# A change to a kernel

A Trainium2 kernel in raw Bass. Each change is traced through the code before it is run; then its result is given, and at the end why.

## The inputs

From the reference program:

~~~python
kernel_name = 'mk_xattn_ffn_d1_seqx_r4_1a51a3'
~~~

The reference program's inputs, by name, type and shape:

~~~text
x: float32 [4, 512, 512]
ctx_2048: float32 [4, 512, 512]
L0_xattn_Wh: float32 [4, 128, 128]
L0_xattn_wg_w: float32 [512, 512]
L0_xattn_wo_w: float32 [512, 512]
L0_xattn_gn_gamma: float32 [512]
L0_xattn_gn_beta: float32 [512]
L0_ffn_Wg: float32 [16, 512]
L0_ffn_W1: float32 [16, 352, 512]
L0_ffn_W3: float32 [16, 352, 512]
L0_ffn_W2: float32 [16, 512, 352]
L0_ffn_Ws1: float32 [704, 512]
L0_ffn_Ws3: float32 [704, 512]
L0_ffn_Ws2: float32 [512, 704]
~~~

## The kernel

This version passes the check below. Parts that the changes do not touch are left out, as marked.

~~~python
from contextlib import ExitStack
import concourse.bass as bass
from concourse import mybir
ALU = mybir.AluOpType
ACT = mybir.ActivationFunctionType
F32 = mybir.dt.float32
F32R = mybir.dt.float32r
BF16 = mybir.dt.bfloat16
I32 = mybir.dt.int32
U32 = mybir.dt.uint32
AX = mybir.AxisListType.X
P = 128
B, S, D = 4, 512, 512
H, HD = 4, 128
KT = D // P
ST = S // P
Q = 32
NQ = P // Q
TOK = B * S
NT = TOK // P
E, G, TOPG, TOPK = 16, 4, 2, 4
EG = E // G
INTER = 352
IC = 3
N_SHARED = 2
XR = 4
XG = 4
GR = 4
NW = E + N_SHARED
W13 = KT * 2 * INTER
WCOL = W13 + IC * D
NR = TOK * TOPK // P + E
NRP = NR + 4
PIECE = 2 * WCOL // NT
LN_EPS, GN_EPS = 1e-5, 1e-3
SENTINEL = -9.0
LAG, PACE = 3, 5
C_ID, C_UP, C_ONE = 0, 128, 256
C_IOTA, C_CAP, C_LT, C_LG, C_TILE, C_KDEC = 384, 400, 416, 672, 688, 768
C_EPS = 784
C_ALL = 786
HC_W, HC_WT = TOK, TOK + HD
HCOL = TOK + 2 * HD
AT_OFF = [0, 512, 896, 1152]
AT_COL = 1280
def pipeline(eng, tiles, parts, ramp=2, ring=2, each_pass=None):
    most = max(a for a, _ in parts)
    least = min(a for a, _ in parts)
    lo = min(max(0, ramp - least), tiles)
    hi = max(lo, tiles - max(0, most))
    hi -= (hi - lo) % ring
    def peeled(s):
        for ahead, fn in parts:
            t = s + ahead
            if 0 <= t < tiles:
                fn(t, t % ring, t // ring)
    for s in range(-max(0, most), lo):
        peeled(s)
    with eng.Fori(0, (hi - lo) // ring) as j:
        if each_pass:
            each_pass(j)
        for u in range(ring):
            for ahead, fn in parts:
                t = lo + u + ahead
                fn(ring * j + t, t % ring, j + t // ring)
    for s in range(hi, tiles - min(0, least)):
        peeled(s)
def stream(eng, phases, aheads, ring, ramp=2):
    most, least = max(aheads), min(aheads)
    starts = [sum(ph[0] for ph in phases[:i]) for i in range(len(phases) + 1)]
    def peeled(s):
        for i, ahead in enumerate(aheads):
            for p, (tiles, looped, fns, each_pass) in enumerate(phases):
                t = s + ahead - starts[p]
                if 0 <= t < tiles and fns[i]:
                    fns[i](t, t % ring, t // ring)
    at = -max(0, most)
    for p, (tiles, looped, fns, each_pass) in enumerate(phases):
        lo = starts[p] + min(max(0, ramp - least), tiles)
        hi = max(lo, starts[p] + tiles - max(0, most))
        hi = hi - (hi - lo) % ring if looped else lo
        while at < lo:
            peeled(at)
            at += 1
        if hi > lo:
            with eng.Fori(0, (hi - lo) // ring) as j:
                if each_pass:
                    each_pass(j)
                for u in range(ring):
                    for i, ahead in enumerate(aheads):
                        t = lo - starts[p] + u + ahead
                        if fns[i]:
                            fns[i](ring * j + t, t % ring, j + t // ring)
            at = hi
    while at < starts[-1] - min(0, least):
        peeled(at)
        at += 1
def xattn_moe(nc, x, heads, wg, wo, gn, wr, wexp, tables, qdecay, out):
    outer = ExitStack()
    with outer:
        def psum(name, shape, dt):
            return outer.enter_context(nc.psum_tensor(name, shape, dt))
        def sem(name):
            return outer.enter_context(nc.semaphore(name))
        def keep(name, shape, dt):
            return outer.enter_context(nc.sbuf_tensor(name, shape, dt))
# ... lines 107 to 115 left out
        with ExitStack() as front:
            wg_hi = front.enter_context(nc.sbuf_tensor("wg_hi", [P, KT, D], F32R))
            wg_lo = front.enter_context(nc.sbuf_tensor("wg_lo", [P, KT, D], F32R))
        with ExitStack() as early:
            def sb1(name, shape, dt):
                return early.enter_context(nc.sbuf_tensor(name, shape, dt))
# ... lines 122 to 135 left out
        with ExitStack() as front:
            xn_hi = front.enter_context(nc.sbuf_tensor("xn_hi", [P, 2, KT, P], F32R))
            xn_lo = front.enter_context(nc.sbuf_tensor("xn_lo", [P, 2, KT, P], F32R))
        with ExitStack() as mid:
            def sb2(name, shape, dt):
                return mid.enter_context(nc.sbuf_tensor(name, shape, dt))
# ... lines 142 to 157 left out
        def sb3(name, shape, dt):
            return keep(name, shape, dt)
        xg = sb3("xg", [P, XG, D], F32)
        xhi = sb3("xhi", [P, 2, KT * P], F32R)
        xlo = sb3("xlo", [P, 2, KT * P], F32R)
# ... lines 163 to 184 left out
        pick = sb3("pick", [P, NT, TOPK * E], F32)
        slotf = sb3("slotf", [P, NT * TOPK], F32)
        sloti = sb3("sloti", [P, NT * TOPK], I32)
        ecmp = sb3("ecmp", [1, NR, E], F32)
        tabf = sb3("tabf", [1, NRP + E], F32)
        order = sb3("order", [1, NRP + E], I32)
        packf = sb3("packf", [1, NR // XG], F32)
        packed = sb3("packed", [1, NR // XG], I32)
        ps = psum("ps", [P, 8, 512], F32)
        gate_d = nc.dram_tensor("gate_d", [TOK, D], F32, kind="Internal").ap()
        xn_d = nc.dram_tensor("xn_d", [TOK, D], F32, kind="Internal").ap()
        xslot_d = nc.dram_tensor("xslot_d", [NR * P, D], F32, kind="Internal").ap()
        yslot_d = nc.dram_tensor("yslot_d", [NR * P, D], F32, kind="Internal").ap()
        qdec_loaded = sem("qdec_loaded")
        c_loaded, w1_loaded, w3_loaded = sem("c_loaded"), sem("w1_loaded"), sem("w3_loaded")
        x_loaded = [sem(f"x_loaded{r}") for r in range(XR)]
        cbf_ready, zero_ready, zeroed = sem("cbf_ready"), sem("zero_ready"), sem("zeroed")
        s1_stats, s1_aggr, s1_std, s1_rstd, s1_xn = (sem(f"s1_{n}") for n in ("stats", "aggr", "std", "rstd", "xn"))
        s1_tr = sem("s1_tr")
        s1_xT, s1_xlo, s1_xnT = sem("s1_xT"), sem("s1_xlo"), sem("s1_xnT")
# ... lines 205 to 210 left out
        s_mm, s_abs, at_max, at_ready, o_mm, o_ready = (sem(n) for n in ("s_mm", "s_abs", "at_max", "at_ready", "o_mm", "o_ready"))
        sum_c, sum_w, sum_mm, sum_ready = (sem(n) for n in ("sum_c", "sum_w", "sum_mm", "sum_ready"))
        o_stats, o_aggr, o_std, o_rstd = (sem(n) for n in ("o_stats", "o_aggr", "o_std", "o_rstd"))
        gate_loaded = [sem(f"gate_loaded{p}") for p in range(2)]
        x3_loaded = [sem(f"x3_loaded{p}") for p in range(2)]
        o_normed, o_gamma, o_beta, gated = (sem(n) for n in ("o_normed", "o_gamma", "o_beta", "gated"))
        a_tr, a_xT, a_mm = (sem(n) for n in ("a_tr", "a_xT", "a_mm"))
        x1_ready, l_stats, l_aggr, l_std, l_rstd, xn_ready = (sem(n) for n in ("x1_ready", "l_stats", "l_aggr", "l_std", "l_rstd", "xn_ready"))
        b_tr, b_xT, r_mm, r_ready = (sem(n) for n in ("b_tr", "b_xT", "r_mm", "r_ready"))
        xn_stored = [sem(f"xn_stored{p}") for p in range(2)]
        rt, rt_exp, rt_sel, rt_mm, rt_slots, rt_done = (sem(n) for n in ("rt", "rt_exp", "rt_sel", "rt_mm", "rt_slots", "rt_done"))
        raw_loaded = [sem(f"raw_loaded{p}") for p in range(2)]
        first_hi, first_lo, w_hi = (sem(n) for n in ("first_hi", "first_lo", "w_hi"))
        w13_ready, w2_ready = sem("w13_ready"), sem("w2_ready")
        xg_loaded = [sem(f"xg_loaded{r}") for r in range(XG)]
        x_tr = sem("x_tr")
        x_hi, x_lo = sem("x_hi"), sem("x_lo")
        mm1 = sem("mm1")
        silu, h_ready, h_tr, h_hi, h_lo, h_pad = (sem(n) for n in ("silu", "h_ready", "h_tr", "h_hi", "h_lo", "h_pad"))
        mm2 = sem("mm2")
        y_out = sem("y_out")
        y_stored = [sem(f"y_stored{p}") for p in range(2)]
        scat_loaded = [sem(f"scat_loaded{r}") for r in range(XR)]
        scattered = [sem(f"scattered{r}") for r in range(XR)]
# ... lines 235 to 238 left out
        def hold(eng, sem, value):
            if type(value) is not int:
                value = eng.snap(eng.to_reg(value))
            eng.wait_ge(c_loaded, 16)
            eng.wait_ge(sem, value)
        def rows(dram, t):
            return dram[bass.ds(t * P, P), :]
        @block.sync
        def _(sp):
            sp.dma_start(xq[:, 0, :], rows(x, 0)).then_inc(x_loaded[0], 16)
            sp.dma_start(const[:, :], tables).then_inc(c_loaded, 16)
            sp.dma_start(xq[:, 1, :], rows(x, 1)).then_inc(x_loaded[1], 16)
            sp.dma_start(wg_sb[:, :, :], wg.rearrange("(k p) n -> p k n", p=P)).then_inc(w1_loaded, 16)
            def load_x(t, r, turn):
                if type(t) is int and t < 2:
                    return
                sp.wait_ge(s1_tr, t + 1)
                sp.dma_start(xq[:, r, :], rows(x, t)).then_inc(x_loaded[r], 16)
            def store_gate(t, r, turn):
                p = r % 2
                sp.wait_ge(s1_gate, 2 + t + 1)
                sp.dma_start(rows(gate_d, t), gate_out[:, p, :]).then_inc(gate_stored[p], 16)
            pipeline(sp, NT, [(3, load_x), (-1, store_gate)], ring=XR)
            sp.dma_start(wo_sb[:, :, :], wo.rearrange("(k p) n -> p k n", p=P)).then_inc(w3_loaded, 16)
# ... lines 263 to 268 left out
            for p in range(2):
                sp.wait_ge(gate_stored[p], 16 * (NT // 2))
            def load_gate(t, p, half):
                if type(t) is not int or t >= 2:
                    sp.wait_ge(a_tr, t - 1)
                sp.dma_start(gin[:, p, :], rows(gate_d, t)).then_inc(gate_loaded[p], 16)
            def load_x3(t, p, half):
                if type(t) is not int or t >= 2:
                    sp.wait_ge(x1_ready, t - 1)
                sp.dma_start(xin[:, p, :], rows(x, t)).then_inc(x3_loaded[p], 16)
            def store_xn(t, p, half):
                sp.wait_ge(xn_ready, t + 1)
                sp.dma_start(rows(xn_d, t), xr[:, p, :]).then_inc(xn_stored[p], 16)
            def load_tile(base, src):
                def fn(t, r, turn):
                    sp.wait_ge(x_tr, base + t + 1)
                    blocks = rows(src, t).rearrange("(c i) (q n) -> i q c n", i=Q, q=NQ)
                    for q in range(NQ):
                        sp.dma_start(xg[q * Q:(q + 1) * Q, r, :].rearrange("i (c n) -> i c n", c=NQ),
                                     blocks[:, q, :, :]).then_inc(xg_loaded[r], 16)
                return fn
            def first_tiles(t, p, half):
                if type(t) is int and t == NT - 2:
                    sp.wait_ge(gated, XG)
                    for r in range(XG):
                        sp.wait_ge(xn_stored[r % 2], 16 * (r // 2 + 1))
                        load_tile(0, xn_d)(r, r, 0)
            pipeline(sp, NT, [(2, load_gate), (-1, store_xn), (1, load_x3), (0, first_tiles)])
            for p in range(2):
                sp.wait_ge(xn_stored[p], 16 * (NT // 2))
            sp.wait_ge(r_ready, NT)
            def next_tile(t, r, turn):
                if type(t) is not int or t >= XG:
                    load_tile(0, xn_d)(t, r, turn)
            def store_y(t, r, turn):
                p = r % 2
                sp.wait_ge(y_out, 2 + NT + t + 1)
                sp.dma_start(rows(yslot_d, t), ysb[:, p, :]).then_inc(y_stored[p], 16)
            def store_out(t, r, turn):
                sp.wait_ge(y_out, 2 + NT + NR + t + 1)
                sp.wait_ge(comb, TOPK * (t + 1))
                sp.dma_start(rows(out, t), x1[:, t, :]).then_inc(out_stored[r % 2], 16)
            def load_scat(t, r, turn):
                if type(t) is not int or t >= XR:
                    sp.wait_ge(scattered[r], 16 * TOPK * turn)
                sp.dma_start(scat[:, r, :], rows(xn_d, t)).then_inc(scat_loaded[r], 16)
            pipeline(sp, NT, [(XG, next_tile), (-2, load_scat)], ring=XG)
            for r in range(XR):
                sp.wait_ge(scattered[r], 16 * TOPK * (NT // XR))
            stream(sp, [(NR, True, (load_tile(NT, xslot_d), store_y, None), None),
                        (NT, False, (load_tile(NT + NR, xn_d), None, store_out), None)], (XG, -1, -3), XG)
            for p in range(2):
                sp.wait_ge(out_stored[p], 16 * (NT // 2))
        @block.gpsimd
        def _(pool):
            def load_head(h):
                if h >= 2:
                    pool.wait_ge(s_mm, ST * (h - 1))
                pool.dma_start(head_in[:, h % 2, :], heads[h, :, :]).then_inc(head_loaded[h % 2], 16)
            pool.memset(zero[:, :], 0.0).then_inc(zero_ready, 1)
# ... lines 329 to 335 left out
            for p in range(2):
                pool.dma_start(raw[:, p, :], wexp[p, :, :]).then_inc(raw_loaded[p], 16)
            def diagonals(h, p, half):
                for j in range(ST):
# ... lines 340 to 347 left out
            def split(o, p, half, before):
# ... lines 349 to 352 left out
                hold(pool, w_hi, 2 * o - 3)
                pool.tensor_tensor(wlo[:, p, up], raw[:, p, up], whi[:, p, up].bitcast(F32), ALU.subtract).then_inc(w13_ready, 1)
                hold(pool, mm2, before)
                pool.tensor_copy(whi[:, p, down], raw[:, p, down]).then_inc(w_hi, 1)
                hold(pool, w_hi, 2 * o - 2)
                pool.tensor_tensor(wlo[:, p, down], raw[:, p, down], whi[:, p, down].bitcast(F32), ALU.subtract).then_inc(w2_ready, 1)
            def next_raw(o, p):
                hold(pool, w13_ready, o + 1)
                hold(pool, w2_ready, o + 1)
                pool.dma_start(raw[:, p, :], wexp[bass.ds(o + 2, 1), :, :].rearrange("a p n -> p (a n)")).then_inc(raw_loaded[p], 16)
            def affine(t, p, half):
                hold(pool, o_normed, t + 1)
                pool.tensor_tensor(o_sb[:, bass.ds(t, 1), :], o_sb[:, bass.ds(t, 1), :], gn_sb[:, 0:1, :], ALU.mult).then_inc(o_gamma, 1)
                hold(pool, o_gamma, t + 1)
                pool.tensor_tensor(o_sb[:, bass.ds(t, 1), :], o_sb[:, bass.ds(t, 1), :], gn_sb[:, 1:2, :], ALU.add).then_inc(o_beta, 1)
            pool.wait_ge(w3_loaded, 48)
            pipeline(pool, NT, [(0, affine)], ramp=0)
            for o in range(2):
                pool.wait_ge(first_lo, NT)
                pool.dma_start(raw[:, o, :], wexp[o + 2, :, :]).then_inc(raw_loaded[o], 16)
            pool.wait_ge(rt_slots, 1)
            pool.wait_ge(zeroed, 16 * (NR // 8))
            for t in range(NT):
                pool.wait_ge(scat_loaded[t % XR], 16 * (t // XR + 1))
# ... lines 377 to 381 left out
            def tiles_through(o):
                return pool.value_load(order[0:1, bass.ds(o + NRP - 2, 1)], min_val=NT, max_val=NT + NR)
            def set_and_next(o, p, half):
                split(o + 2, p, half + 1, tiles_through(o + 2))
                next_raw(o + 2, p)
# ... lines 387 to 389 left out
            for p in range(2):
                pool.wait_ge(y_stored[p], 16 * (NR // 2))
            pool.wait_ge(w2_ready, NW)
            for t in range(NT):
                if t >= GR:
                    pool.wait_ge(comb, TOPK * (t - GR + 1))
                for k in range(TOPK):
                    pool.indirect_dma_start(
                        out=gath[:, t % GR, k, :], out_offset=None, in_=yslot_d,
                        in_offset=bass.IndirectOffsetOnAxis(ap=sloti[:, t * TOPK + k:t * TOPK + k + 1], axis=0)).then_inc(gathered[t % GR], 16)
        @block.scalar
        def _(act):
# ... lines 402 to 406 left out
            def wg_split():
                act.wait_ge(w1_loaded, 16)
                for k in range(KT):
                    act.activation(wg_hi[:, k, :], wg_sb[:, k, :], ACT.Copy).then_inc(wg_high, 1)
            def std_1(t, p, half):
                act.wait_ge(s1_aggr, t + 1)
                act.activation(sd1[:, p, 0:1], mv1[:, p, 1:2], ACT.Sqrt, bias=const[:, C_EPS:C_EPS + 1]).then_inc(s1_std, 1)
            def evac_1(t, p, half):
                act.wait_ge(s1_tr, XR + t + 1)
                act.wait_ge(s1_mm, t + 1)
                act.activation(xn_hi[:, p, :, :], ps[:, p, :], ACT.Copy).then_inc(s1_xT, 1)
            def keep_1(t, p, half):
                act.wait_ge(s1_xlo, t + 1)
                act.activation(xnT[:, :, bass.ds(t * P, P)], ps[:, p, :].rearrange("p (k n) -> p k n", k=KT), ACT.Copy).then_inc(s1_xnT, 1)
            def relu_1(t, p, half):
                act.wait_ge(s1_mm, 2 + t + 1)
                if type(t) is not int or t >= 2:
                    act.wait_ge(gate_stored[p], 16 * half)
                act.activation(gate_out[:, p, :], ps[:, 2 + p, :], ACT.Relu).then_inc(s1_gate, 1)
            def wg_first(t, p, half):
                if type(t) is int and t == 1:
                    wg_split()
            pipeline(act, NT, [(2, std_1), (2, wg_first), (0, evac_1), (-1, relu_1), (0, keep_1)])
            def head(h, p, half):
                act.wait_ge(o_mm, ST * h)
                for tt in range(ST):
                    act.wait_ge(v_mm, ST * h + tt + 1)
                    act.activation(v_sb[:, tt, :], ps[:, (1 + tt) % 2, :], ACT.Copy).then_inc(v_ready, 1)
                act.wait_ge(sum_mm, h + 1)
                act.wait_ge(o_ready, ST * h)
                act.activation(v_sum, ps[:, 1, :], ACT.Copy).then_inc(sum_ready, 1)
                for j in range(ST):
                    act.wait_ge(s_mm, ST * h + j + 1)
                    n = S - P * j
                    act.activation(at_sb[:, AT_OFF[j]:AT_OFF[j] + n], ps[:, 4 + j % 2, 0:n], ACT.Abs,
                                   scale=const[:, bass.ds(C_KDEC + h * ST + j, 1)]).then_inc(s_abs, 1)
# ... lines 443 to 450 left out
            def first_high(t, p, half):
                act.activation(whi_all[:, bass.ds(t * PIECE, PIECE)], raw_all[:, bass.ds(t * PIECE, PIECE)], ACT.Copy).then_inc(first_hi, 1)
            def evac_a(t, p, half):
                act.wait_ge(a_tr, t + 1)
                if type(t) is not int or t >= 2:
                    act.wait_ge(a_mm, t - 1)
                act.activation(xT[:, p, :, :], ps[:, p, :], ACT.Copy).then_inc(a_xT, 1)
            def evac_b(t, p, half):
                act.wait_ge(b_tr, t + 1)
                if type(t) is not int or t >= 2:
                    act.wait_ge(r_mm, t - 1)
                act.activation(xT2[:, p, :, :], ps[:, 4 + p, :], ACT.Copy).then_inc(b_xT, 1)
            def std_3(t, p, half):
                act.wait_ge(l_aggr, t + 1)
                act.activation(sd1[:, p, 0:1], mv1[:, p, 1:2], ACT.Sqrt, bias=const[:, C_EPS:C_EPS + 1]).then_inc(l_std, 1)
            pipeline(act, NT, [(1, evac_a), (-1, evac_b), (0, std_3), (0, first_high)])
            act.wait_ge(rt, 2)
            act.activation(score[:, :, :], score[:, :, :], ACT.Exp).then_inc(rt_exp, 1)
            def silu_g(base):
                def fn(t, p, half):
                    act.wait_ge(mm1, 2 + base + t + 1)
                    act.wait_ge(h_ready, base + t)
                    act.activation(sg[:, :], ps[:, 2, 0:INTER], ACT.Silu).then_inc(silu, 1)
                return fn
            def x_high(base):
                def fn(t, p, half):
                    act.wait_ge(x_tr, XG + base + t + 1)
                    act.wait_ge(mm1, base + t + 1)
                    act.activation(xhi[:, p, :], ps[:, p, :], ACT.Copy).then_inc(x_hi, 1)
                return fn
            def h_high(base):
                def fn(t, p, half):
                    act.wait_ge(h_tr, base + t + 1)
                    act.wait_ge(mm2, base + t)
                    act.activation(hhi[:, :], ps[:, 4, 0:IC * P], ACT.Copy).then_inc(h_hi, 1)
                return fn
            def y_evac(t, p, half):
                act.wait_ge(mm2, NT + t + 1)
                if type(t) is not int or t >= 2:
                    act.wait_ge(y_stored[p], 16 * half)
                act.activation(ysb[:, p, :], ps[:, 5 + p, :], ACT.Copy).then_inc(y_out, 1)
            pipeline(act, NT, [(1, x_high(0)), (0, silu_g(0)), (0, h_high(0))])
            stream(act, [(NR, True, (x_high(NT), silu_g(NT), y_evac, h_high(NT)), None),
                         (NT, True, (x_high(NT + NR), silu_g(NT + NR), None, h_high(NT + NR)), None)], (1, 0, -1, 0), 2)
        @block.tensor
        def _(pe):
            pe.sem_inc(s1_tr, XR)
            pe.sem_inc(s1_mm, 2)
            pe.sem_inc(mm1, 2)
            pe.wait_ge(c_loaded, 16)
            def transposes(dst, src, n, done):
                for k in range(n):
                    mm = pe.transpose(dst[:, k * P:(k + 1) * P], src[:, k * P:(k + 1) * P], ident)
                mm.then_inc(done, 1)
            def tr_1(t, r, turn):
                p = r % 2
                pe.wait_ge(s1_xn, t + 1)
                if type(t) is not int or t >= 2:
                    pe.wait_ge(s1_xlo, t - 1)
                    pe.wait_ge(s1_xnT, t - 1)
                transposes(ps[:, p, :], xq[:, r, :], KT, s1_tr)
            def gate_1(t, r, turn):
                p = r % 2
                pe.wait_ge(s1_xlo, t + 1)
# ... lines 515 to 525 left out
            def head(h, p, half):
                ctxT = head_in[:, p, 0:TOK]
                w = head_in[:, p, HC_W:HC_W + HD]
                wT = head_in[:, p, HC_WT:HC_WT + HD]
                pe.wait_ge(head_loaded[p], 16 * (half + 1))
                pe.wait_ge(v_ready, ST * h)
                pe.matmul(ps[:, 0, 0:HD], wT, wT, start=True, stop=True).then_inc(g_mm, 1)
                for tt in range(ST):
                    if tt == 1:
                        pe.wait_ge(g_ready, h + 1)
                    if tt >= 2:
                        pe.wait_ge(v_ready, ST * h + tt - 1)
                    for b in range(B):
                        mm = pe.matmul(ps[:, (1 + tt) % 2, b * HD:(b + 1) * HD], ctxT[:, b * S + tt * P:b * S + (tt + 1) * P], w,
                                       start=True, stop=True)
                    mm.then_inc(v_mm, 1)
                pe.wait_ge(v_ready, ST * h + ST - 1)
                pe.wait_ge(sum_w, B * (h + 1))
                pe.matmul(ps[:, 1, :], ones, w_sum, start=True, stop=True).then_inc(sum_mm, 1)
                for b in range(B):
                    pe.wait_ge(q_ready, B * h + max(b - 1, 0))
                    pe.matmul(ps[:, 2 + b % 2, :], g_sb[:, :], xnT[:, bass.ds(h, 1), b * S:(b + 1) * S],
                              start=True, stop=True).then_inc(q_mm, 1)
                pe.wait_ge(q_ready, B * h + B)
                for j in range(ST):
                    pe.wait_ge(s_abs, ST * h + max(j - 1, 0))
                    for b in range(B):
                        mm = pe.matmul(ps[:, 4 + j % 2, 0:S - P * j], ctxT[:, b * S + j * P:b * S + (j + 1) * P],
                                       q_sb[:, b, P * j:S], start=(b == 0), stop=(b == B - 1))
                    mm.then_inc(s_mm, 1)
                pe.wait_ge(v_ready, ST * h + ST)
                for i in range(ST):
                    pe.wait_ge(at_ready, ST * h + i + 1)
                    pe.wait_ge(o_ready, ST * h + max(i - 1, 0))
                    for j in range(i + 1):
                        a = at_sb[:, AT_OFF[j] + (i - j) * P:AT_OFF[j] + (i - j + 1) * P]
                        mm = pe.matmul(ps[:, 6 + i % 2, :], a, v_sb[:, j, :], start=(j == 0), stop=(j == i))
                    mm.then_inc(o_mm, 1)
# ... lines 564 to 567 left out
            def tr_a(t, p, half):
                pe.wait_ge(gated, t + 1)
                if type(t) is not int or t >= 2:
                    pe.wait_ge(a_xT, t - 1)
                transposes(ps[:, p, :], gin[:, p, :], KT, a_tr)
# ... lines 573 to 579 left out
            def tr_b(t, p, half):
                pe.wait_ge(xn_ready, t + 1)
                if type(t) is not int or t >= 2:
                    pe.wait_ge(b_xT, t - 1)
                transposes(ps[:, 4 + p, :], xr[:, p, :], KT, b_tr)
            def router(t, p, half):
                pe.wait_ge(b_xT, t + 1)
                if type(t) is not int or t >= 2:
                    pe.wait_ge(r_ready, t - 1)
# ... lines 589 to 591 left out
            pipeline(pe, NT, [(1, tr_a), (0, proj), (-1, tr_b), (-2, router)])
            def route(t, r, turn):
                if type(t) is not int or t != 1:
                    return
# ... lines 596 to 603 left out
            def up(base, which):
                def fn(t, r, turn):
                    p = r % 2
                    a, need = which(t, 2 + r)
                    pe.wait_ge(x_lo, base + t + 1)
                    pe.wait_ge(h_ready, base + t)
                    pe.wait_ge(w13_ready, need)
                    for m in range(2):
                        for k in range(KT):
                            c = (2 * k + m) * INTER
                            xh, xl = xhi[:, p, k * P:(k + 1) * P], xlo[:, p, k * P:(k + 1) * P]
                            wh, wl = whi[:, a, c:c + INTER], wlo[:, a, c:c + INTER]
                            pe.matmul(ps[:, 2 + m, 0:INTER], xh, wh, start=(k == 0), stop=False)
                            pe.matmul(ps[:, 2 + m, 0:INTER], xh, wl, start=False, stop=False)
                            mm = pe.matmul(ps[:, 2 + m, 0:INTER], xl, wh, start=False, stop=(k == KT - 1))
                    mm.then_inc(mm1, 1)
                return fn
            def down(base, which):
                def fn(t, r, turn):
                    p = r % 2
                    a, need = which(t, (r + 2) % XG)
                    pe.wait_ge(h_lo, base + t + 1)
                    pe.wait_ge(w2_ready, need)
                    pe.wait_ge(y_out, base + t + 1)
                    for k in range(IC):
                        c = W13 + k * D
                        hh, hl = hhi[:, k * P:(k + 1) * P], hlo[:, k * P:(k + 1) * P]
                        wh, wl = whi[:, a, c:c + D], wlo[:, a, c:c + D]
                        pe.matmul(ps[:, 5 + p, :], hh, wh, start=(k == 0), stop=False)
                        pe.matmul(ps[:, 5 + p, :], hh, wl, start=False, stop=False)
                        mm = pe.matmul(ps[:, 5 + p, :], hl, wh, start=False, stop=(k == IC - 1))
                    mm.then_inc(mm2, 1)
                return fn
            def tr_h(base):
                def fn(t, p, half):
                    pe.wait_ge(h_ready, base + t + 1)
                    pe.wait_ge(h_lo, base + t)
                    transposes(ps[:, 4, :], hx[:, :], IC, h_tr)
                return fn
            words = []
            def load_words(j):
                words[:] = [pe.value_load(packed[0:1, bass.ds(j + i, 1)], min_val=0, max_val=32 ** XG - 1) for i in range(2)]
# ... lines 646 to 658 left out
        def _(dve):
            def norm_1(t, r, turn):
                p = r % 2
                hold(dve, x_loaded[r], 16 * (turn + 1))
# ... lines 663 to 667 left out
                dve.wait_ge(s1_rstd, t + 1)
                dve.tensor_scalar(xq[:, r, :], xq[:, r, :], mv1[:, p, 0:1], sd1[:, p, 1:2], ALU.subtract, ALU.mult).then_inc(s1_xn, 1)
            def low_1(t, r, turn):
                p = r % 2
                dve.wait_ge(s1_xT, t + 1)
                if type(t) is not int or t >= 2:
                    dve.wait_ge(s1_mm, t + 1)
                dve.tensor_tensor(xn_lo[:, p, :, :], ps[:, p, :].rearrange("p (k n) -> p k n", k=KT),
                                  xn_hi[:, p, :, :].bitcast(F32), ALU.subtract).then_inc(s1_xlo, 1)
            def wg_rest(t, r, turn):
                if type(t) is int and t == 1:
                    for k in range(KT):
                        dve.wait_ge(wg_high, k + 1)
                        dve.tensor_tensor(wg_lo[:, k, :], wg_sb[:, k, :], wg_hi[:, k, :].bitcast(F32), ALU.subtract).then_inc(wg_low, 1)
            pipeline(dve, NT, [(2, norm_1), (2, wg_rest), (0, low_1)], ring=XR)
            dve.sem_inc(x_tr, XG)
            dve.wait_ge(qdec_loaded, 16)
            def head(h, p, half):
                dve.wait_ge(g_mm, h + 1)
                dve.wait_ge(q_mm, B * h)
                dve.tensor_copy(g_sb[:, :], ps[:, 0, 0:HD]).then_inc(g_ready, 1)
                dve.wait_ge(sum_mm, h)
                dve.wait_ge(sum_w, B * h)
                dve.tensor_reduce(ctx_sum[:, :], head_in[:, p, 0:TOK].rearrange("p (b s) -> p b s", b=B), AX, ALU.add).then_inc(sum_c, 1)
                dve.wait_ge(sum_c, h + 1)
                for b in range(B):
                    dve.tensor_scalar(w_sum[:, b * HD:(b + 1) * HD], head_in[:, p, HC_W:HC_W + HD], ctx_sum[:, b:b + 1], None,
                                      ALU.mult).then_inc(sum_w, 1)
                dve.wait_ge(s_mm, ST * h)
                for b in range(B):
                    dve.wait_ge(q_mm, B * h + b + 1)
                    dve.tensor_tensor(q_sb[:, b:b + 1, :], ps[:, 2 + b % 2:3 + b % 2, :], qdec[:, bass.ds(h, 1), :], ALU.mult).then_inc(q_ready, 1)
                for j in range(ST):
                    dve.wait_ge(s_abs, ST * h + j + 1)
                    blk = at_sb[:, AT_OFF[j]:AT_OFF[j] + S - P * j]
                    dve.tensor_scalar(blk, blk, 1.0, 0.0, ALU.subtract, ALU.max).then_inc(at_max, 1)
                dve.wait_ge(sum_ready, h + 1)
                for i in range(ST):
                    dve.wait_ge(o_mm, ST * h + i + 1)
                    dve.tensor_tensor(o_sb[:, :, :].rearrange("p (b i) n -> p b i n", i=ST)[:, :, i, bass.ds(h * HD, HD)],
                                      ps[:, 6 + i % 2, :].rearrange("p (b n) -> p b n", b=B), v_sum.rearrange("p (b n) -> p b n", b=B),
                                      ALU.add).then_inc(o_ready, 1)
                    dve.wait_ge(o_ready, ST * h + i + 1)
                    for b in range(B):
                        t = b * ST + i
                        st = dve.bn_stats(st3[:, t, bass.ds(h, 1), :], o_sb[:, t, bass.ds(h * HD, HD)])
                st.then_inc(o_stats, 1)
# ... lines 715 to 723 left out
            def first_low(t, p, half):
                dve.wait_ge(first_hi, t + 1)
                at = bass.ds(t * PIECE, PIECE)
                dve.tensor_tensor(wlo_all[:, at], raw_all[:, at], whi_all[:, at].bitcast(F32), ALU.subtract).then_inc(first_lo, 1)
            def norm_o(t, p, half):
                dve.tensor_scalar(o_sb[:, bass.ds(t, 1), :], o_sb[:, bass.ds(t, 1), :], mv3[:, bass.ds(t, 1), 0],
                                  sd3[:, 1, bass.ds(t, 1)], ALU.subtract, ALU.mult).then_inc(o_normed, 1)
            def gate_o(t, p, half):
                dve.wait_ge(o_beta, t + 1)
                dve.wait_ge(gate_loaded[p], 16 * (half + 1))
                dve.tensor_tensor(gin[:, p:p + 1, :], gin[:, p:p + 1, :], o_sb[:, bass.ds(t, 1), :], ALU.mult).then_inc(gated, 1)
            def norm_x1(t, p, half):
# ... lines 736 to 745 left out
                if type(t) is not int or t >= 2:
                    dve.wait_ge(b_tr, t - 1)
                    dve.wait_ge(xn_stored[p], 16 * half)
                dve.tensor_scalar(xr[:, p:p + 1, :], x1[:, bass.ds(t, 1), :], mv1[:, p, 0:1], sd1[:, p, 1:2],
                                  ALU.subtract, ALU.mult).then_inc(xn_ready, 1)
            def keep_logits(t, p, half):
                dve.wait_ge(r_mm, t + 1)
                dve.tensor_copy(logits[:, bass.ds(t, 1), :], ps[:, 6 + p:7 + p, 0:E]).then_inc(r_ready, 1)
            pipeline(dve, NT, [(3, norm_o), (2, gate_o), (0, norm_x1), (-1, first_low), (-2, keep_logits)])
            dve.wait_ge(first_lo, NT)
            dve.sem_inc(w13_ready, 2)
            dve.sem_inc(w2_ready, 2)
            steps = [0]
            def step(ins):
                steps[0] += 1
                ins.then_inc(rt, 1)
                dve.wait_ge(rt, steps[0])
            dve.wait_ge(r_ready, NT)
            for p in range(2):
                dve.wait_ge(xn_stored[p], 16 * (NT // 2))
            dve.memset(hx[:, :], 0.0).then_inc(h_pad, 1)
            step(dve.tensor_reduce(rmax[:, 0, :], logits[:, :, :], AX, ALU.max))
            step(dve.tensor_tensor(score[:, :, :], logits[:, :, :], rmax[:, 0, :, None].to_broadcast([P, NT, E]), ALU.subtract))
            def h_mult(base):
                def fn(t, p, half):
                    dve.wait_ge(silu, base + t + 1)
                    dve.wait_ge(h_tr, base + t)
                    dve.tensor_tensor(hx[:, 0:INTER], ps[:, 3, 0:INTER], sg[:, :], ALU.mult).then_inc(h_ready, 1)
                return fn
            def x_turn(base):
                def fn(t, r, turn):
                    p = r % 2
                    dve.wait_ge(xg_loaded[r], 16 * NQ * (base // XG + turn + 1))
                    if base or type(t) is not int or t >= 2:
                        dve.wait_ge(x_lo, base + t - 1)
                    dve.transpose(ps[:, p, :], xg[:, r, :].rearrange("p (c k j) -> p k c j", c=NQ, k=KT)).then_inc(x_tr, 1)
                return fn
            def x_low(base):
                def fn(t, r, turn):
                    p = r % 2
                    dve.wait_ge(x_hi, base + t + 1)
                    dve.tensor_tensor(xlo[:, p, :], ps[:, p, :], xhi[:, p, :].bitcast(F32), ALU.subtract).then_inc(x_lo, 1)
                return fn
            def h_low(base):
                def fn(t, p, half):
                    dve.wait_ge(h_hi, base + t + 1)
                    dve.tensor_tensor(hlo[:, :], ps[:, 4, 0:IC * P], hhi[:, :].bitcast(F32), ALU.subtract).then_inc(h_lo, 1)
                return fn
            def add_shared(base):
              def fn(t, r, turn):
                p = r % 2
                dve.wait_ge(mm2, base + t + 1)
                dve.tensor_tensor(x1[:, bass.ds(t, 1), :], x1[:, bass.ds(t, 1), :], ps[:, 5 + p:6 + p, :], ALU.add).then_inc(y_out, 1)
              return fn
# ... lines 800 to 844 left out
            def r_slots():
                step(dve.tensor_tensor(pick[:, :, :].rearrange("p t (k e) -> p t k e", k=TOPK), hot,
                                       slot[:, :].rearrange("p (t e) -> p t e", t=NT)[:, :, None, :].to_broadcast([P, NT, TOPK, E]), ALU.mult))
                step(dve.tensor_reduce(slotf[:, :], pick[:, :, :].rearrange("p t (k e) -> p (t k) e", k=TOPK), AX, ALU.add))
                dve.tensor_copy(sloti[:, :], slotf[:, :]).then_inc(rt_slots, 1)
            def r_tables():
# ... lines 851 to 863 left out
                dve.tensor_copy(packed[:, :], packf[:, :]).then_inc(rt_done, 1)
            def route(t, r, turn):
                if type(t) is int and t < 4:
                    for part in ((r_scores, r_groups), (r_experts,), (r_places, r_slots), (r_tables,))[t]:
                        part()
            issued = {"comb": 0, "y_out": 2 + NT + NR}
            def add_last(t, r, turn):
                p = r % 2
                dve.wait_ge(mm2, NT + NR + t + 1)
                if issued["comb"]:
                    dve.wait_ge(comb, issued["comb"])
                dve.tensor_tensor(x1[:, t:t + 1, :], x1[:, t:t + 1, :], ps[:, 5 + p:6 + p, :], ALU.add).then_inc(y_out, 1)
                issued["y_out"] += 1
            def combine(quarter):
                def fn(s, r, turn):
                    begin, end = (max(0, min(TOPK * NT, ((4 * u + v) - 4 * LAG) * PACE // 4)) for u, v in ((s, quarter), (s, quarter + 1)))
                    for n in range(begin, end):
                        t, k = n // TOPK, n % TOPK
                        if k == 0:
                            dve.wait_ge(gathered[t % GR], 16 * TOPK * (t // GR + 1))
                        dve.wait_ge(y_out, issued["y_out"])
                        if n:
                            dve.wait_ge(comb, n)
                        dve.scalar_tensor_tensor(x1[:, t:t + 1, :], gath[:, t % GR, k:k + 1, :], top8[:, t:t + 1, k],
                                                 x1[:, t:t + 1, :], ALU.mult, ALU.add).then_inc(comb, 1)
                        issued["comb"] += 1
                return fn
            pipeline(dve, NT, [(2, x_turn(0)), (1, x_low(0)), (0, h_mult(0)), (-1, add_shared(0)), (0, h_low(0)), (1, route)], ring=XG)
            stream(dve, [(NR, True, (x_turn(NT), None, x_low(NT), None, h_mult(NT), None, None, h_low(NT), None), None),
                         (NT, False, (x_turn(NT + NR), combine(0), x_low(NT + NR), combine(1), h_mult(NT + NR), add_last, combine(2),
                                      h_low(NT + NR), combine(3)), None)], (2, 0, 1, 0, 0, -1, 0, 0, 0), XG)
def constants():
    import numpy as np
    c = np.zeros((P, C_ALL), np.float32)
    r = np.arange(P)
    c[:, C_ID:C_ID + P] = np.eye(P)
    c[:, C_UP:C_UP + P] = r[:, None] < r[None, :]
    c[:, C_ONE:C_ONE + P] = 1.0
    e = np.arange(E)
    c[:, C_IOTA:C_IOTA + E] = e
    c[:, C_CAP:C_CAP + E] = P * e
    c[:, C_LT:C_LT + E * E] = (e[None, :] < e[:, None]).reshape(-1)
    g = np.arange(G)
    c[:, C_LG:C_LG + G * G] = (g[None, :] < g[:, None]).reshape(-1)
    c[:, C_TILE:C_TILE + NR] = np.arange(NR)
    c[:, C_EPS] = LN_EPS
    c[:, C_EPS + 1] = GN_EPS
    gam = 1.0 - 2.0 ** (-5.0 - np.arange(H, dtype=np.float64))
    query = gam[:, None] ** -np.arange(S, dtype=np.float64)[None, :]
    key = 1.0 / query / np.sqrt(np.cumsum(query, axis=1)) / np.sqrt(float(HD))
    c[:, C_KDEC:C_KDEC + H * ST] = key.reshape(H * ST, P).T
    return c, query.astype(np.float32)
def kernel(**inputs):
    import numpy as np
    import concourse.bacc as bacc
    from concourse.bass_utils import run_bass_kernel_spmd as run
    x = np.ascontiguousarray(inputs["x"]).reshape(TOK, D)
    ctxT = np.ascontiguousarray(inputs["ctx_2048"]).reshape(TOK, D).T.reshape(H, HD, TOK)
    wh = np.ascontiguousarray(inputs["L0_xattn_Wh"])
    heads = np.concatenate([ctxT, wh, wh.transpose(0, 2, 1)], axis=2)
    gn = np.stack([inputs["L0_xattn_gn_gamma"], inputs["L0_xattn_gn_beta"]])
    def pieces(w1, w3, w2):
        def blocked(w):
            return w.T.reshape(NQ, KT, Q, INTER).transpose(1, 0, 2, 3).reshape(KT, P, INTER)
        up = np.stack([blocked(w1), blocked(w3)], axis=2)
        down = np.zeros((IC * P, D), w2.dtype)
        down[:INTER] = w2.T
        return np.concatenate([up.transpose(1, 0, 2, 3).reshape(P, W13),
                               down.reshape(IC, P, D).transpose(1, 0, 2).reshape(P, IC * D)], axis=1)
    w1, w3, w2 = (np.asarray(inputs[f"L0_ffn_W{n}"]) for n in (1, 3, 2))
    s1, s3, s2 = (np.asarray(inputs[f"L0_ffn_Ws{n}"]) for n in (1, 3, 2))
    shared = [pieces(s1[i * INTER:(i + 1) * INTER], s3[i * INTER:(i + 1) * INTER], s2[:, i * INTER:(i + 1) * INTER])
              for i in range(N_SHARED)]
    wexp = np.stack([shared[0]] + [pieces(w1[e], w3[e], w2[e]) for e in range(E)] + [shared[1]])
    tables, qdecay = constants()
    arrays = {"x_in": x, "heads_in": heads, "wg_in": inputs["L0_xattn_wg_w"], "wo_in": inputs["L0_xattn_wo_w"],
              "gn_in": gn, "router_in": np.asarray(inputs["L0_ffn_Wg"]).T, "wexp_in": wexp,
              "tables_in": tables, "qdecay_in": qdecay}
    arrays = {n: np.ascontiguousarray(a) for n, a in arrays.items()}
    nc = bacc.Bacc("TRN2", target_bir_lowering=False, num_devices=1)
    aps = [nc.dram_tensor(n, a.shape, mybir.dt.from_np(a.dtype), kind="ExternalInput").ap() for n, a in arrays.items()]
    out = nc.dram_tensor("y_out", (B, S, D), F32, kind="ExternalOutput").ap()
    xattn_moe(nc, *aps, out.rearrange("b s d -> (b s) d"))
    r = run(nc, [arrays], core_ids=[0])
    return r.results[0]["y_out"]
~~~

## The check

Each version is built for the chip and then run in the instruction-level simulator with its race detector on. The run must end, and the outputs must be finite and agree with the reference within bounds. A version can fail by a data race, a semaphore race, a deadlock, NaN or inf, wrong values, a read of memory that it has not written, or a refusal by the build. The simulator fills memory that was never written with NaN and refuses most reads of bytes that still belong to an earlier tile.

## Change 1, to the kernel above

~~~diff
--- before.py
+++ after.py
@@ -192,6 +192,7 @@
         packed = sb3("packed", [1, NR // XG], I32)
         ps = psum("ps", [P, 8, 512], F32)
         gate_d = nc.dram_tensor("gate_d", [TOK, D], F32, kind="Internal").ap()
+        xt_d = nc.dram_tensor("xt_d", [TOK, D], F32, kind="Internal").ap()
         xn_d = nc.dram_tensor("xn_d", [TOK, D], F32, kind="Internal").ap()
         xslot_d = nc.dram_tensor("xslot_d", [NR * P, D], F32, kind="Internal").ap()
         yslot_d = nc.dram_tensor("yslot_d", [NR * P, D], F32, kind="Internal").ap()
@@ -217,6 +218,7 @@
         a_tr, a_xT, a_mm = (sem(n) for n in ("a_tr", "a_xT", "a_mm"))
         x1_ready, l_stats, l_aggr, l_std, l_rstd, xn_ready = (sem(n) for n in ("x1_ready", "l_stats", "l_aggr", "l_std", "l_rstd", "xn_ready"))
         b_tr, b_xT, r_mm, r_ready = (sem(n) for n in ("b_tr", "b_xT", "r_mm", "r_ready"))
+        xt_stored = [sem(f"xt_stored{p}") for p in range(2)]
         xn_stored = [sem(f"xn_stored{p}") for p in range(2)]
         rt, rt_exp, rt_sel, rt_mm, rt_slots, rt_done = (sem(n) for n in ("rt", "rt_exp", "rt_sel", "rt_mm", "rt_slots", "rt_done"))
         raw_loaded = [sem(f"raw_loaded{p}") for p in range(2)]
@@ -279,27 +281,35 @@
             def store_xn(t, p, half):
                 sp.wait_ge(xn_ready, t + 1)
                 sp.dma_start(rows(xn_d, t), xr[:, p, :]).then_inc(xn_stored[p], 16)
-            def load_tile(base, src):
+            def load_block(t, r, turn):
+                sp.wait_ge(x_lo, NT + t - XG + 1)
+                blocks = rows(xslot_d, t).rearrange("(c i) (q n) -> i q c n", i=Q, q=NQ)
+                for q in range(NQ):
+                    sp.dma_start(xg[q * Q:(q + 1) * Q, r, :].rearrange("i (c n) -> i c n", c=NQ),
+                                 blocks[:, q, :, :]).then_inc(xg_loaded[r], 16)
+            def load_shared(base):
                 def fn(t, r, turn):
-                    sp.wait_ge(x_tr, base + t + 1)
-                    blocks = rows(src, t).rearrange("(c i) (q n) -> i q c n", i=Q, q=NQ)
-                    for q in range(NQ):
-                        sp.dma_start(xg[q * Q:(q + 1) * Q, r, :].rearrange("i (c n) -> i c n", c=NQ),
-                                     blocks[:, q, :, :]).then_inc(xg_loaded[r], 16)
-                return fn
+                    if base or type(t) is not int or t >= XG:
+                        sp.wait_ge(x_lo, base + t - XG + 1)
+                    sp.dma_start(xg[:, r, :], rows(xt_d, t)).then_inc(xg_loaded[r], 16)
+                return fn
+            def store_xt(t, p, *_):
+                sp.wait_ge(b_xT, t + 1)
+                sp.dma_start(rows(xt_d, t), xT2[:, p % 2, :, :].rearrange("p k n -> p (k n)")).then_inc(xt_stored[p % 2], 16)
             def first_tiles(t, p, half):
                 if type(t) is int and t == NT - 2:
                     sp.wait_ge(gated, XG)
                     for r in range(XG):
-                        sp.wait_ge(xn_stored[r % 2], 16 * (r // 2 + 1))
-                        load_tile(0, xn_d)(r, r, 0)
-            pipeline(sp, NT, [(2, load_gate), (-1, store_xn), (1, load_x3), (0, first_tiles)])
+                        sp.wait_ge(xt_stored[r % 2], 16 * (r // 2 + 1))
+                        load_shared(0)(r, r, 0)
+            pipeline(sp, NT, [(2, load_gate), (-1, store_xn), (1, load_x3), (-2, store_xt), (0, first_tiles)])
             for p in range(2):
                 sp.wait_ge(xn_stored[p], 16 * (NT // 2))
+                sp.wait_ge(xt_stored[p], 16 * (NT // 2))
             sp.wait_ge(r_ready, NT)
             def next_tile(t, r, turn):
                 if type(t) is not int or t >= XG:
-                    load_tile(0, xn_d)(t, r, turn)
+                    load_shared(0)(t, r, turn)
             def store_y(t, r, turn):
                 p = r % 2
                 sp.wait_ge(y_out, 2 + NT + t + 1)
@@ -315,8 +325,8 @@
             pipeline(sp, NT, [(XG, next_tile), (-2, load_scat)], ring=XG)
             for r in range(XR):
                 sp.wait_ge(scattered[r], 16 * TOPK * (NT // XR))
-            stream(sp, [(NR, True, (load_tile(NT, xslot_d), store_y, None), None),
-                        (NT, False, (load_tile(NT + NR, xn_d), None, store_out), None)], (XG, -1, -3), XG)
+            stream(sp, [(NR, True, (load_block, store_y, None), None),
+                        (NT, False, (load_shared(NT + NR), None, store_out), None)], (XG, -1, -3), XG)
             for p in range(2):
                 sp.wait_ge(out_stored[p], 16 * (NT // 2))
         @block.gpsimd
@@ -459,6 +469,7 @@
                 act.wait_ge(b_tr, t + 1)
                 if type(t) is not int or t >= 2:
                     act.wait_ge(r_mm, t - 1)
+                    act.wait_ge(xt_stored[p], 16 * half)
                 act.activation(xT2[:, p, :, :], ps[:, 4 + p, :], ACT.Copy).then_inc(b_xT, 1)
             def std_3(t, p, half):
                 act.wait_ge(l_aggr, t + 1)
@@ -472,11 +483,16 @@
                     act.wait_ge(h_ready, base + t)
                     act.activation(sg[:, :], ps[:, 2, 0:INTER], ACT.Silu).then_inc(silu, 1)
                 return fn
-            def x_high(base):
-                def fn(t, p, half):
-                    act.wait_ge(x_tr, XG + base + t + 1)
+            def x_high_routed(t, r, turn):
+                p = r % 2
+                act.wait_ge(x_tr, t + 1)
+                act.wait_ge(mm1, NT + t + 1)
+                act.activation(xhi[:, p, :], ps[:, p, :], ACT.Copy).then_inc(x_hi, 1)
+            def x_high_shared(base):
+                def fn(t, r, turn):
+                    act.wait_ge(xg_loaded[r], (16 * NT + 16 * NQ * NR) // XG * (base > 0) + 16 * (turn + 1))
                     act.wait_ge(mm1, base + t + 1)
-                    act.activation(xhi[:, p, :], ps[:, p, :], ACT.Copy).then_inc(x_hi, 1)
+                    act.activation(xhi[:, r % 2, :], xg[:, r, :], ACT.Copy).then_inc(x_hi, 1)
                 return fn
             def h_high(base):
                 def fn(t, p, half):
@@ -484,14 +500,15 @@
                     act.wait_ge(mm2, base + t)
                     act.activation(hhi[:, :], ps[:, 4, 0:IC * P], ACT.Copy).then_inc(h_hi, 1)
                 return fn
-            def y_evac(t, p, half):
+            def y_evac(t, r, turn):
+                p = r % 2
                 act.wait_ge(mm2, NT + t + 1)
                 if type(t) is not int or t >= 2:
-                    act.wait_ge(y_stored[p], 16 * half)
+                    act.wait_ge(y_stored[p], 16 * (XG // 2 * turn + r // 2))
                 act.activation(ysb[:, p, :], ps[:, 5 + p, :], ACT.Copy).then_inc(y_out, 1)
-            pipeline(act, NT, [(1, x_high(0)), (0, silu_g(0)), (0, h_high(0))])
-            stream(act, [(NR, True, (x_high(NT), silu_g(NT), y_evac, h_high(NT)), None),
-                         (NT, True, (x_high(NT + NR), silu_g(NT + NR), None, h_high(NT + NR)), None)], (1, 0, -1, 0), 2)
+            pipeline(act, NT, [(1, x_high_shared(0)), (0, silu_g(0)), (0, h_high(0))], ring=XG)
+            stream(act, [(NR, True, (x_high_routed, silu_g(NT), y_evac, h_high(NT)), None),
+                         (NT, True, (x_high_shared(NT + NR), silu_g(NT + NR), None, h_high(NT + NR)), None)], (1, 0, -1, 0), XG)
         @block.tensor
         def _(pe):
             pe.sem_inc(s1_tr, XR)
@@ -680,7 +697,6 @@
                         dve.wait_ge(wg_high, k + 1)
                         dve.tensor_tensor(wg_lo[:, k, :], wg_sb[:, k, :], wg_hi[:, k, :].bitcast(F32), ALU.subtract).then_inc(wg_low, 1)
             pipeline(dve, NT, [(2, norm_1), (2, wg_rest), (0, low_1)], ring=XR)
-            dve.sem_inc(x_tr, XG)
             dve.wait_ge(qdec_loaded, 16)
             def head(h, p, half):
                 dve.wait_ge(g_mm, h + 1)
@@ -763,6 +779,7 @@
             dve.wait_ge(r_ready, NT)
             for p in range(2):
                 dve.wait_ge(xn_stored[p], 16 * (NT // 2))
+                dve.wait_ge(xt_stored[p], 16 * (NT // 2))
             dve.memset(hx[:, :], 0.0).then_inc(h_pad, 1)
             step(dve.tensor_reduce(rmax[:, 0, :], logits[:, :, :], AX, ALU.max))
             step(dve.tensor_tensor(score[:, :, :], logits[:, :, :], rmax[:, 0, :, None].to_broadcast([P, NT, E]), ALU.subtract))
@@ -772,19 +789,17 @@
                     dve.wait_ge(h_tr, base + t)
                     dve.tensor_tensor(hx[:, 0:INTER], ps[:, 3, 0:INTER], sg[:, :], ALU.mult).then_inc(h_ready, 1)
                 return fn
-            def x_turn(base):
-                def fn(t, r, turn):
-                    p = r % 2
-                    dve.wait_ge(xg_loaded[r], 16 * NQ * (base // XG + turn + 1))
-                    if base or type(t) is not int or t >= 2:
-                        dve.wait_ge(x_lo, base + t - 1)
-                    dve.transpose(ps[:, p, :], xg[:, r, :].rearrange("p (c k j) -> p k c j", c=NQ, k=KT)).then_inc(x_tr, 1)
-                return fn
+            def x_turn(t, r, turn):
+                p = r % 2
+                dve.wait_ge(xg_loaded[r], 16 * NT // XG + 16 * NQ * (turn + 1))
+                dve.wait_ge(x_lo, NT + t - 1)
+                dve.transpose(ps[:, p, :], xg[:, r, :].rearrange("p (c k j) -> p k c j", c=NQ, k=KT)).then_inc(x_tr, 1)
             def x_low(base):
                 def fn(t, r, turn):
                     p = r % 2
                     dve.wait_ge(x_hi, base + t + 1)
-                    dve.tensor_tensor(xlo[:, p, :], ps[:, p, :], xhi[:, p, :].bitcast(F32), ALU.subtract).then_inc(x_lo, 1)
+                    whole = ps[:, p, :] if base == NT else xg[:, r, :]
+                    dve.tensor_tensor(xlo[:, p, :], whole, xhi[:, p, :].bitcast(F32), ALU.subtract).then_inc(x_lo, 1)
                 return fn
             def h_low(base):
                 def fn(t, p, half):
@@ -888,9 +903,9 @@
                                                  x1[:, t:t + 1, :], ALU.mult, ALU.add).then_inc(comb, 1)
                         issued["comb"] += 1
                 return fn
-            pipeline(dve, NT, [(2, x_turn(0)), (1, x_low(0)), (0, h_mult(0)), (-1, add_shared(0)), (0, h_low(0)), (1, route)], ring=XG)
-            stream(dve, [(NR, True, (x_turn(NT), None, x_low(NT), None, h_mult(NT), None, None, h_low(NT), None), None),
-                         (NT, False, (x_turn(NT + NR), combine(0), x_low(NT + NR), combine(1), h_mult(NT + NR), add_last, combine(2),
+            pipeline(dve, NT, [(1, x_low(0)), (0, h_mult(0)), (-1, add_shared(0)), (0, h_low(0)), (1, route)], ring=XG)
+            stream(dve, [(NR, True, (x_turn, None, x_low(NT), None, h_mult(NT), None, None, h_low(NT), None), None),
+                         (NT, False, (None, combine(0), x_low(NT + NR), combine(1), h_mult(NT + NR), add_last, combine(2),
                                       h_low(NT + NR), combine(3)), None)], (2, 0, 1, 0, 0, -1, 0, 0, 0), XG)
 def constants():
     import numpy as np
@@ -922,9 +937,11 @@
     wh = np.ascontiguousarray(inputs["L0_xattn_Wh"])
     heads = np.concatenate([ctxT, wh, wh.transpose(0, 2, 1)], axis=2)
     gn = np.stack([inputs["L0_xattn_gn_gamma"], inputs["L0_xattn_gn_beta"]])
-    def pieces(w1, w3, w2):
-        def blocked(w):
-            return w.T.reshape(NQ, KT, Q, INTER).transpose(1, 0, 2, 3).reshape(KT, P, INTER)
+    def plain(w):
+        return w.T.reshape(KT, P, INTER)
+    def blocked(w):
+        return w.T.reshape(NQ, KT, Q, INTER).transpose(1, 0, 2, 3).reshape(KT, P, INTER)
+    def pieces(w1, w3, w2, blocked):
         up = np.stack([blocked(w1), blocked(w3)], axis=2)
         down = np.zeros((IC * P, D), w2.dtype)
         down[:INTER] = w2.T
@@ -932,9 +949,9 @@
                                down.reshape(IC, P, D).transpose(1, 0, 2).reshape(P, IC * D)], axis=1)
     w1, w3, w2 = (np.asarray(inputs[f"L0_ffn_W{n}"]) for n in (1, 3, 2))
     s1, s3, s2 = (np.asarray(inputs[f"L0_ffn_Ws{n}"]) for n in (1, 3, 2))
-    shared = [pieces(s1[i * INTER:(i + 1) * INTER], s3[i * INTER:(i + 1) * INTER], s2[:, i * INTER:(i + 1) * INTER])
+    shared = [pieces(s1[i * INTER:(i + 1) * INTER], s3[i * INTER:(i + 1) * INTER], s2[:, i * INTER:(i + 1) * INTER], plain)
               for i in range(N_SHARED)]
-    wexp = np.stack([shared[0]] + [pieces(w1[e], w3[e], w2[e]) for e in range(E)] + [shared[1]])
+    wexp = np.stack([shared[0]] + [pieces(w1[e], w3[e], w2[e], blocked) for e in range(E)] + [shared[1]])
     tables, qdecay = constants()
     arrays = {"x_in": x, "heads_in": heads, "wg_in": inputs["L0_xattn_wg_w"], "wo_in": inputs["L0_xattn_wo_w"],
               "gn_in": gn, "router_in": np.asarray(inputs["L0_ffn_Wg"]).T, "wexp_in": wexp,
~~~

### Trace

**Step 1. The hunks.**
- `xt_d`: new Internal DRAM tensor, [2048, 512] F32. `xt_stored`: two new semaphores.
- SP: `load_tile` becomes `load_block` (routed, 4 DMAs) and `load_shared(base)` (1 DMA from `xt_d`). `store_xt` joins the attention pipeline at -2. Two more final waits.
- ACT: `evac_b` waits on `xt_stored[p]`. `x_high` becomes `x_high_routed` (PSUM banks 0/1) and `x_high_shared` (from `xg`). `y_evac` is indexed by `r, turn`. Rings become `XG`.
- DVE: the initial `sem_inc(x_tr, XG)` goes, `xt_stored` waits come, `x_turn` is routed only, and `x_low` reads `xg` when base is not NT. The shared pipeline loses its +2 part.
- Host: shared up-weights use `plain`, experts `blocked`.

**Step 2. Layout.** NT=16, NR=80, XG=4, KT=4. `tr_b` transposes `xr` columns k*128.. into `ps[:, 4+p, k*128..]`. So `xT2[:, p, k, n]` holds feature k*128+partition of token n. `store_xt` writes that as [128, 512], and `load_shared` returns it to `xg[:, r, :]`. `up` takes `xhi[:, p, k*P:(k+1)*P]` against row (k, partition) of the weights. `plain` gives `w.T.reshape(KT, P, INTER)`, feature k*128+p, which matches. `wexp[0]` and `wexp[17]` are plain and 1 to 16 blocked; the routed tiles keep the 32×32 turn. Token columns are in natural order, so `add_shared` and `add_last` add to the right rows.

**Step 3. Is `xT2` legal as a DMA source, and at what precision?** Its declaration is left out. The indexing shows [P, 2, KT, P]. `xt_d` is F32, so an F32 `xT2` would not cast on SP. The remaining precision rests on the unseen dtype; `evac_b` makes no low part, which suits an F32 router operand.

**Step 4. Can two `xt` stores of one parity share the semaphore in flight?** The Trainium skill warns of that for DMA semaphores. `store_xt(t)` waits `b_xT >= t+1`, and `evac_b(t)` first waits `xt_stored[p] >= 16*half`. For t=2 that is 16, tile 0 landed; for t=15, 112, seven odd tiles landed. Stores of one parity are serial, and the same wait closes the overwrite of `xT2[:, p]`.

**Step 5. Pipeline bounds on SP.** Least is now -2: lo=4, hi=14. Peeled s=-2..3, loop 4..13, peeled 14..17. `first_tiles` needs an int t=14, met at s=14. By then `store_xt` has been issued through tile 12, and the waits 16,16,32,32 cover tiles 0..3. `store_xt(15)` is at s=17, and both semaphores are then awaited at 128 before `next_tile`.

**Step 6. Can `store_xt` close a cycle?** At SP step s it waits for `evac_b(s-2)`, ACT step s-1. That needs `tr_b(s-2)` (PE step s-1), `r_mm >= s-3`, and the store of tile s-4, issued at SP step s-2. `tr_b(s-2)` is preceded by `tr_a(s)`, which needs `gated >= s+1`, from `gate_o(s)` in DVE step s-2. Its gate load was issued at SP step s-2. All dependencies point to earlier SP steps. No cycle.

**Step 7. `xg_loaded` totals.** Shared: 4 tiles of 16 per slot = 64. Routed: 20 tiles of 64 = 1280. `x_turn(0)` waits 64+64=128. `x_high_shared(96)` waits (256+5120)//4 = 1344, plus 16*(turn+1). The totals agree. Reuse: `load_shared` t=4 waits `x_lo >= 1`, `load_block` t=0 waits 13 (tile 12), last `load_shared` t=15 waits 108 (tile 107). `x_low` follows `x_hi`, so both readers of the slot are finished, and each earlier load was awaited at its full count.

**Step 8. Does DVE read `xg` unordered in `x_low(0)`?** It waits `x_hi >= t+1`; ACT incremented that only after waiting `xg_loaded[r]`. The load is ordered through ACT. Operands are SBUF, all 128 partitions, same start quadrant.

**Step 9. Lost edge: ACT formerly waited on `x_tr`, hence on DVE.** Could `xhi` now be written too early, over retired buffers? Before the pipeline ACT executes `act.wait_ge(rt, 2)`. DVE reaches rt 2 only after `r_ready >= 16` and the `xn_stored` and `xt_stored` waits. That restores the order. `sg` and `hhi` are written after `mm1` and `h_tr`, both downstream of DVE's `x_lo`.

**Step 10. `x_tr` and banks 0/1.** `x_tr` now counts routed tiles from zero; `x_high_routed` waits t+1. The printed lines contain no other wait on it. `x_turn(t)` waits `x_lo >= 16+t-1`: t=2 requires 17, tile 16 done, issued at DVE s=-1 before s=0. Both readers of the bank are done then. `mm1` starts at 2, so `16+t+1` means tile 14+t multiplied and `xhi[p]` free; the shared form is the same with its base.

**Step 11. DVE pipeline with most=1.** lo=3, hi=15 (12 steps, divisible by 4). Peeled s=-1..2 gives `route` t=0,1,2,3, so every routing part runs. At s=-1 `x_low(0)` needs `x_hi` 1, after ACT's Exp, whose `rt` 2 DVE has already given. The loop's `x_low` t=4..15 fits; `add_shared` finishes at s=16. The inner lines of the routing are left out.

**Step 12. ACT rings.** Shared pipeline: most 1, least 0, lo=2, hi=15-1=14. Stream: phase one 3..79 (76 steps), phase two 83..95 (12). Slots stay aligned since 80 and 16 divide by 4. `y_evac`: t=7 is turn 1, r=3, so 16*(2+1)=48, odd tiles 1,3,5 stored. That equals 16*(t//2). Its t<2 calls are peeled.

**Step 13. Later SP waits.** `next_tile(9)` at s=5 precedes `load_scat(3)` and needs `x_lo >= 6`, tile 5. DVE reaches that without the scatter, since the first weights need no routing. `load_scat(4)` at s=6 waits for scatter 0, fed by `rt_slots` from DVE s=1 and by earlier scat loads. In the stream `load_block(s+4)` needs `x_low(s)`, at DVE step s-1, whose `x_turn(s+1)` uses a load from SP step s-3. `store_y(s-1)` follows with `y_evac(s-1)`, whose `x_high(s+1)` needs the same turned tile. `load_shared(96)` t=0 at s=76 needs `x_lo >= 93`, tile 92, already due. No cycle.

**Step 14. Weighing.** No fault was found. The riskiest access is ACT's first direct write of `xhi` from `xg` without the old DVE edge, closed by `act.wait_ge(rt, 2)`; next is the `xT2` store, closed by `act.wait_ge(xt_stored[p], 16 * half)`. Residual doubt lies in the hidden `xT2` declaration and hidden uses of `x_tr`. The forecast is a pass.

Verdict before the run: it passes the check (chance of passing: 90 in 100).

### Result

The version passed the check. It also gave the right result on a Trainium2 chip.

## Why change 1 passed

A near version failed with a data race:

~~~text
RaceCondition: Single-core race (core 0)
WRITE(pick) without proper synchronization with prior op READ(xT2) that updates xt_stored0 to 128, but this WRITE only waited on xt_stored0 >= 112. The prior op is SDMA packets on HWDGE queue of SP (qSPDynamicHW) engines 0,1,2,3,4,5,6,7,8,9,10,11,12,13,14,15 (#113 on engine 0).
Prior Instruction I-314 :  SP DMACopy wait:S[b_xT]>=15 out=[dt.float32@xt_d_set+917504:[[512, 128], [1, 512]]] in=[dt.float32@xT2_set:[[1024, 128], [1, 512]]] queue=qSPDynamicHW mode=Copy oob_is_err=True cce_op=AluOpType.bypass single_packet=False ant_dge_precooked=True  update:S[xt_stored0]+=16
[cut]
~~~

From that version to this one:

~~~diff
--- before.py
+++ after.py
@@ -780,4 +780,5 @@
             for p in range(2):
                 dve.wait_ge(xn_stored[p], 16 * (NT // 2))
+                dve.wait_ge(xt_stored[p], 16 * (NT // 2))
             dve.memset(hx[:, :], 0.0).then_inc(h_pad, 1)
             step(dve.tensor_reduce(rmax[:, 0, :], logits[:, :, :], AX, ALU.max))
~~~

The new DMA `store_xt` makes SP a late reader of `xT2`. Before this change no printed DMA read it, and DVE's `dve.wait_ge(r_ready, NT)` covered the router's use.

In the near version SP's copy (`wait:S[b_xT]>=15`) raises `xt_stored0` to 128. Its offset 917504 is 14 * 65536 elements, so it is tile 14, the eighth even tile. DVE had inherited only 112 = 16 * 7, which matches `act.wait_ge(xt_stored[p], 16 * half)` in `evac_b(14)`. That wait covers tile 12, not the store of tile 14.

`r_ready` shows that the matmuls have finished, not that the DMA has read `xT2`. SP's own final waits at 128 do not hold DVE. Nor does `x_low`: by `r_slots` it has followed only tiles 0 to 2, which SP loads in `first_tiles`, before those final waits.

`pick` occupies bytes that `xT2` held, by the message; the declaration of `xT2` is left out, likely a released buffer. The one differing line, `dve.wait_ge(xt_stored[p], 16 * (NT // 2))`, waits for 128 on both semaphores before DVE's routing work.

The rule comes from the message and the code: a compute engine's write to a reused buffer needs its last DMA reader's completion. The Trainium skill adds that only the full count proves a DMA complete.

The trace in hindsight. The forecast was right. 

Step 9 came nearest. It asks about writes "over retired buffers" and cites the "xn_stored and xt_stored waits" on DVE, but only for ACT's `xhi`. It never follows DVE's own write of `pick` over `xT2`. Step 4 closes the overwrite of `xT2` by `evac_b`, recounted at 112 for tile 15, which is exactly the count that was too small for `pick`. Step 14 therefore names `act.wait_ge(rt, 2)` as the riskiest access's guard and misses the DVE wait.

Step 3 rested on the unseen dtype of `xT2`, steps 10 and 11 partly on left-out lines. The pass settles the doubts about that declaration and hidden uses of `x_tr` for the simulator; the chip run also gave the right result.

To carry over. When a change adds a DMA that reads a buffer whose bytes are later reused, check that every engine that writes the reused bytes is ordered after the last DMA's full count. A per-slot wait inside the loop leaves the last store of each slot uncovered.
